# A change to a kernel

A Trainium2 kernel in Tile for eight cores. Each change is traced through the code before it is run; then its result is given, and at the end why.

## The inputs

From the reference program:

~~~python
kernel_name = 'mk_rec_standalone_d1_rec_c916c6'
_drawn_inputs = setup_float32
def setup_float32(seed: int = 0):
    np.random.seed(seed)
    _w = jnp.asarray
    def _rec_inputs():
        import jax
        import jax.numpy as jnp
        _rk = jax.random.key(0)
        r_embedded_features = -0.000611745 + 1.00059 * jax.random.normal(jax.random.fold_in(_rk, 1), (1024, 39, 16), jnp.float32)
        return r_embedded_features
    r_embedded_features = _rec_inputs()
    def _L0_rec_setup():
        import jax, jax.numpy as jnp
        import numpy as np
        B, F0, D = (4096, 39, 16)
        CIN = [128, 128, 128]
        def _cin_layer(X0, Xi, W, b):
            H = W.shape[0]
            F0_, Fi = (X0.shape[1], Xi.shape[1])
            Wr = W.reshape(H, F0_, Fi)
            return jnp.einsum('hjk,bjd,bkd->bhd', Wr, X0, Xi) + b[None, :, None]
        key = jax.random.key(0)
        ks = jax.random.split(key, 4)
        x = jax.random.normal(ks[0], (B, F0, D), dtype=jnp.float32)
        fields = [F0] + CIN
        inp = {'embedded_features': x}
        for i in range(len(CIN)):
            cin = F0 * fields[i]
            cout = fields[i + 1]
            kw = jax.random.fold_in(ks[1], i)
            inp[f'W{i}'] = jax.random.normal(kw, (cout, cin), dtype=jnp.float32) / np.sqrt(cin)
            inp[f'b{i}'] = jnp.zeros((cout,), dtype=jnp.float32)
        return inp
    _L0_rec_all = _L0_rec_setup()
    _L0_rec_in = {k: v for k, v in _L0_rec_all.items() if k in ('W0', 'b0', 'W1', 'b1', 'W2', 'b2', )}
    del _L0_rec_all
    return {
        "r_embedded_features": r_embedded_features,
        "L0_rec_W0": _L0_rec_in["W0"],
        "L0_rec_b0": _L0_rec_in["b0"],
        "L0_rec_W1": _L0_rec_in["W1"],
        "L0_rec_b1": _L0_rec_in["b1"],
        "L0_rec_W2": _L0_rec_in["W2"],
        "L0_rec_b2": _L0_rec_in["b2"],
    }
def setup_float32(seed=0):
    import zlib
    import numpy as np
    out = dict(_drawn_inputs(seed))
    spreads = {'L0_rec_b0': (0.0, 0.1), 'L0_rec_b1': (0.0, 0.1), 'L0_rec_b2': (0.0, 0.1)}
    factors = {}
    for name, (base, spread) in spreads.items():
        noise = np.random.default_rng([zlib.crc32(name.encode()), seed]).standard_normal(out[name].shape)
        drawn = base * np.exp(spread * noise) if base else spread * noise
        out[name] = jnp.asarray(drawn.astype(out[name].dtype))
    for name, factor in factors.items():
        out[name] = (out[name] * factor).astype(out[name].dtype)
    return out
def setup_inputs():
    return {k: jnp.asarray(v).astype(jnp.bfloat16) for k, v in setup_float32(0).items()}
~~~

## The kernel

This version passes the check below.

~~~python
from contextlib import ExitStack
import concourse.bass as bass
from concourse import mybir
from concourse.masks import make_identity
BF = mybir.dt.bfloat16
F32 = mybir.dt.float32
ACTF = mybir.ActivationFunctionType
MULT = mybir.AluOpType.mult
ADD = mybir.AluOpType.add
ET = mybir.EngineType
AXX = mybir.AxisListType.X
F = 39
D = 16
H = 128
P = 128
NB = [16, 32, 32, 32, 16]
NC = len(NB)
B0 = [sum(NB[:c]) for c in range(NC)]
BL = B0[-1]
XR = 59
def input_shard_spec():
    return {"r_embedded_features": (("core_a", "core_b", "hbm"), None, None)}
def view(ap, dims, off=0, parts=None, p0=0):
    p = ap.ap[0]
    return bass.AP(ap.tensor, ap.offset + p0 * p[0] + off, [[p[0], parts or p[1]]] + [list(x) for x in dims])
def kernel(tc, ins, outs):
    nc = tc.nc
    x0 = ins["r_embedded_features"]
    w0, w1, w2 = (ins["L0_rec_W%d" % i] for i in range(3))
    b0, b1, b2 = (ins["L0_rec_b%d" % i] for i in range(3))
    out = outs[0]
    with (
        tc.tile_pool(name="const", bufs=1) as cst,
        tc.tile_pool(name="zp", bufs=3) as zp,
        tc.tile_pool(name="bp", bufs=2) as bp,
        tc.tile_pool(name="ps", bufs=2, space=bass.MemoryType.PSUM) as ps,
        tc.tile_pool(name="ps1", bufs=1, space=bass.MemoryType.PSUM) as ps1,
        tc.tile_pool(name="dr", bufs=1, space=bass.MemoryType.DRAM) as dr,
        ExitStack() as ms,
    ):
        ms.enter_context(tc.manual_schedule(engines={ET.PE, ET.DVE, ET.Activation, ET.SP}))
        def ctile(shape, dt, name):
            return cst.tile(shape, dt, name=name)
        xn = ctile([P, XR, D], BF, "xn")
        wb = ctile([P, 58, F], BF, "wb")
        w1n = ctile([P, F * H], BF, "w1n")
        w2n = ctile([P, F * H], BF, "w2n")
        bb = ctile([P, 3], BF, "bb")
        b2r = ctile([1, H], BF, "b2r")
        w0v = w0[:, :].rearrange("h (j k) -> h j k", j=F)
        def load_w1(a, b):
            nc.sync.dma_start(out=w1n[:, a * H:b * H], in_=w1[:, a * H:b * H])
        nc.sync.dma_start(out=xn[:, 0:F, :], in_=x0[:, :, :])
        nc.scalar.dma_start(out=xn[:, F:XR, :], in_=x0[:, 0:XR - F, :])
        nc.sync.dma_start(out=wb[:, 0:F, :], in_=w0v)
        nc.scalar.dma_start(out=wb[:, F:58, :], in_=w0v[:, 0:58 - F, :])
        ident = ctile([P, P], BF, "ident")
        make_identity(nc, ident[:])
        for i, b in enumerate((b0, b1, b2)):
            nc.gpsimd.dma_start(out=bb[:, i:i + 1], in_=b[:].unsqueeze(1))
        nc.gpsimd.dma_start(out=b2r[:], in_=b2[:].unsqueeze(0))
        load_w1(36, 39)
        load_w1(0, 12)
        load_w1(12, 24)
        sel = ctile([XR, 8, 3, F], BF, "sel")
        nc.vector.tensor_copy(out=sel[:, 7, :, :], in_=view(ident[:], [[0, 3], [1, F]], 0, parts=XR))
        nc.vector.tensor_copy(out=sel[:, 0:7, :, :], in_=view(ident[:], [[3, 7], [1, 3], [1, F]], 0, parts=XR))
        rsel = ctile([P, 4, 4, 32], BF, "rsel")
        for r in range(4):
            nc.vector.tensor_copy(out=rsel[:, r, :, :], in_=view(ident[:], [[0, 4], [4, 32]], r))
        mask = ctile([P, 8], F32, "mask")
        nc.vector.tensor_reduce(out=mask[:], in_=ident[:].rearrange("p (b d) -> p b d", d=D), axis=AXX, op=ADD)
        xq = ctile([P, 16, 40], BF, "xq")
        nc.vector.memset(xq[:, :, 39:40], 1.0)
        ones = ctile([1, P], BF, "ones")
        nc.vector.memset(ones[:], 16.0)
        xt = ctile([XR, 2048], BF, "xt")
        xs = dr.tile([XR, 2048], BF, name="xs")
        tps = []
        for half in range(2):
            tp = ps.tile([XR, 8, P], BF, name="tp", tag="t")
            for d in range(8):
                nc.tensor.transpose(tp[:, d, :], xn[:, :, half * 8 + d], ident[:])
            tps.append(tp)
        def xt_evac(eng, half, ba, bb_):
            dst = xt[:, ba * D:bb_ * D].rearrange("p (b d) -> p d b", d=D)[:, half * 8:half * 8 + 8, :]
            src = tps[half][:, :, ba:bb_]
            if eng == 0:
                nc.scalar.copy(out=dst, in_=src)
            else:
                nc.vector.tensor_copy(out=dst, in_=src)
        e0 = NB[0]
        xt_evac(0, 0, 0, e0)
        xt_evac(0, 1, 0, e0)
        nc.sync.dma_start(out=xs[:, 0:e0 * D], in_=xt[:, 0:e0 * D])
        wa = ctile([P, F, 58], BF, "wa")
        nc.vector.tensor_copy(out=wa[:, :, 0:F], in_=wb[:, 0:F, :])
        nc.vector.tensor_copy(out=wa[:, :, F:58], in_=wb[:, 0:F, 0:58 - F])
        nc.vector.memset(view(wb[:], [[F + 1, F]]), 0.0)
        ws = ctile([P, 7, 3, F], BF, "ws")
        w0t = ctile([117, 7, H], BF, "w0t")
        def w0_add(a, b):
            ns = 3 if b < 7 else 2
            nc.vector.tensor_tensor(out=ws[:, a:b, 0:ns, :], in0=view(wa[:], [[3, b - a], [1, ns], [59, F]], 3 * a),
                                    in1=view(wb[:], [[3 * F, b - a], [F, ns], [F + 1, F]], 3 * F * a), op=ADD)
        def w0_tr(a, b):
            tpw = ps1.tile([117, 4, H], BF, name="tpw", tag="res")
            m = 117 if b < 7 else 78
            for t in range(a, b):
                nc.tensor.transpose(tpw[0:m, t - a, :], view(ws[:], [[1, m]], t * 117), ident[:])
            nc.scalar.copy(out=w0t[0:m, a:b, :], in_=tpw[0:m, 0:b - a, :])
        bf = ctile([P, 3], F32, "bf")
        w0_add(0, 4)
        w0_add(4, 6)
        w0_add(6, 7)
        nc.vector.tensor_copy(out=bf[:], in_=bb[:])
        b2x = ctile([P, 1], F32, "b2x")
        nc.vector.tensor_scalar_mul(out=b2x[:], in0=bf[:, 2:3], scalar1=16.0)
        ar = ctile([117, 2048], BF, "ar")
        xsv = xs[:, :]
        XW = xsv.ap[0][0]
        def xsrc(dims, off):
            return bass.AP(xsv.tensor, xsv.offset + off, [list(x) for x in dims])
        def load_bt(c):
            n, o = NB[c] * D, B0[c] * D
            bt = bp.tile([117, 7, n], BF, name="bt", tag="bt")
            for s in range(3):
                nt = 7 if s < 2 else 6
                nc.sync.dma_start(out=bt[s * F:(s + 1) * F, 0:nt, :], in_=xsrc([[XW, F], [3 * XW, nt], [1, n]], o + s * XW))
            return bt
        def load_xr_nat(c):
            n, o = NB[c] * D, B0[c] * D
            xr = bp.tile([P, 12, n], BF, name="xr", tag="xr")
            nc.sync.dma_start(out=xr[:, 9:12, :], in_=xsrc([[0, 128], [XW, 3], [1, n]], o + 36 * XW))
            return xr
        def load_xr(c, xr, ga, gb, eng=None):
            n, o = NB[c] * D, B0[c] * D
            for j in range(4):
                (eng or nc.sync).dma_start(out=xr[32 * j:32 * j + 32, ga:gb, :],
                                           in_=xsrc([[0, 32], [4 * XW, gb - ga], [1, n]], o + (4 * ga + j) * XW))
        w1t = ctile([P, F, H], BF, "w1t")
        w2t = ctile([P, F, H], BF, "w2t")
        def prep_w(dst, i0, srcs):
            for q in range(0, len(srcs), 8):
                n = min(8, len(srcs) - q)
                tpw = ps.tile([P, 8, H], BF, name="tpw2", tag="t")
                for i in range(n):
                    nc.tensor.transpose(tpw[:, i, :], srcs[q + i], ident[:])
                nc.scalar.copy(out=dst[:, i0 + q:i0 + q + n, :], in_=tpw[:, 0:n, :])
        def w1g(g):
            return [view(w1n[:], [[4, 128]], 4 * g * H + r) for r in range(4)]
        x1 = ctile([P, 2048], BF, "x1")
        def l1_mm(acc, z, m, a, b):
            for t in range(a, b):
                nc.tensor.matmul(acc[:], lhsT=w0t[0:m, t, :], rhs=z[0:m, t - a, :], start=(t == 0), stop=(t == 6))
        def l1_first():
            c, n, o = 0, NB[0] * D, 0
            acc = ps1.tile([P, n], F32, name="acc1", tag="acc1")
            sp = []
            ap_ = ps.tile([117, n], F32, name="selp", tag="g")
            nc.tensor.matmul(ap_[:], lhsT=view(sel[:], [[1, 117]], 7 * 117), rhs=xt[:, 0:n], start=True, stop=True)
            nc.scalar.copy(out=ar[:, 0:n], in_=ap_[:])
            for q in range(4):
                a, b = 2 * q, min(2 * q + 2, 7)
                m = 117 if b < 7 else 78
                bq = ps.tile([117, 2, n], F32, name="selp", tag=("acc2", "g")[q % 2])
                for t in range(a, b):
                    nc.tensor.matmul(bq[0:m, t - a, :], lhsT=view(sel[:], [[1, m]], t * 117), rhs=xt[:, 0:n],
                                     start=True, stop=True)
                z = ctile([117, 2, n], BF, "z0%d" % q)
                nc.vector.tensor_tensor(out=z[0:m, 0:b - a, :], in0=bq[0:m, 0:b - a, :],
                                        in1=view(ar[:], [[0, b - a], [1, n]], 0, parts=m), op=MULT)
                sp.append((z, m, a, b))
            xt_evac(1, 0, e0, P)
            w0_tr(0, 4)
            xt_evac(0, 1, e0, P)
            prep_w(w1t, 36, [view(w1n[:], [[1, 128]], j * H) for j in (36, 37, 38)])
            w0_tr(4, 6)
            w0_tr(6, 7)
            prep_w(w1t, 0, w1g(0) + w1g(1))
            for z, m, a, b in sp:
                l1_mm(acc, z, m, a, b)
            nc.scalar.activation(out=x1[:, 0:n], in_=acc[:], func=ACTF.Identity, bias=bf[:, 0:1])
            xk = bp.tile([P, 4, n], BF, name="xk", tag="xk")
            for h in range(2):
                rp = ps.tile([P, 2, n], F32, name="rp", tag="g")
                for r in range(2):
                    nc.tensor.matmul(rp[:, r, :], lhsT=view(rsel[:], [[1, 128]], (2 * h + r) * 128), rhs=x1[:, 0:n],
                                     start=True, stop=True)
                nc.scalar.copy(out=xk[:, 2 * h:2 * h + 2, :], in_=rp[:])
            return xk
        def layer1(c, bt):
            n, o = NB[c] * D, B0[c] * D
            acc = ps1.tile([P, n], F32, name="acc1", tag="acc1")
            for a, b in ((0, 6), (6, 7)):
                m = 117 if b < 7 else 78
                z = zp.tile([P, b - a, n], BF, name="z", tag="z")
                nc.vector.tensor_tensor(out=z[0:m, :, :], in0=bt[0:m, a:b, :],
                                        in1=view(ar[:], [[0, b - a], [1, n]], o, parts=m), op=MULT)
                l1_mm(acc, z, m, a, b)
            nc.scalar.activation(out=x1[:, o:o + n], in_=acc[:], func=ACTF.Identity, bias=bf[:, 0:1])
            xd = dr.tile([P, n], BF, name="xd%d" % c)
            nc.sync.dma_start(out=xd[:, :], in_=x1[:, o:o + n])
            xk = bp.tile([P, 4, n], BF, name="xk", tag="xk")
            for j in range(4):
                nc.sync.dma_start(out=xk[32 * j:32 * j + 32, :, :], in_=xd[:, :].rearrange("(q r) n -> q r n", r=4))
            return xk
        x2 = ctile([P, 2048], BF, "x2")
        x2t = ctile([P, 16, P], BF, "x2t")
        G = ctile([P, 40, P], BF, "G")
        def l2_nat(c, acc, xr):
            n, o = NB[c] * D, B0[c] * D
            z = zp.tile([P, 3, n], BF, name="z", tag="z")
            nc.vector.tensor_tensor(out=z[:], in0=xr[:, 9:12, :], in1=view(x1[:], [[0, 3], [1, n]], o), op=MULT)
            for i in range(3):
                nc.tensor.matmul(acc[:], lhsT=w1t[:, 36 + i, :], rhs=z[:, i, :], start=(i == 0), stop=False)
        def l2_unit(c, acc, xr, xk, r, ga, gb, last=False):
            n = NB[c] * D
            z = zp.tile([P, gb - ga, n], BF, name="z", tag="z")
            nc.vector.tensor_tensor(out=z[:], in0=xr[:, ga:gb, :], in1=view(xk[:], [[0, gb - ga], [1, n]], r * n), op=MULT)
            for g in range(ga, gb):
                nc.tensor.matmul(acc[:], lhsT=w1t[:, 4 * g + r, :], rhs=z[:, g - ga, :], start=False,
                                 stop=(last and g == gb - 1))
        def l2_end(c, acc):
            n, o = NB[c] * D, B0[c] * D
            nc.scalar.activation(out=x2[:, o:o + n], in_=acc[:], func=ACTF.Identity, bias=bf[:, 1:2])
        bd = ctile([P, 16, 8, 40], BF, "bd")
        def prep_bd_x():
            tpx = ps.tile([P, 16, 40], BF, name="tpx", tag="t")
            for t in range(16):
                nc.tensor.transpose(tpx[:, t, 0:F], xt[0:F, t * 128:(t + 1) * 128], ident[0:F, 0:F])
            nc.scalar.copy(out=xq[:, :, 0:F], in_=tpx[:, :, 0:F])
        def prep_bd(a, b_):
            for b in range(a, b_):
                nc.scalar.activation(out=bd[:, :, b, :], in_=xq[:], func=ACTF.Copy, scale=mask[:, b:b + 1])
        def gram_t(c):
            nt, t0 = NB[c] // 8, B0[c] // 8
            tpx = ps.tile([P, nt, P], BF, name="tpg", tag="t")
            for i in range(nt):
                nc.tensor.transpose(tpx[:, i, :], x2[:, (t0 + i) * 128:(t0 + i + 1) * 128], ident[:])
            nc.scalar.copy(out=x2t[:, t0:t0 + nt, :], in_=tpx[:])
        def gram_g(c):
            nt, t0 = NB[c] // 8, B0[c] // 8
            for i in range(nt):
                t = t0 + i
                gp = ps.tile([P, 8, 40], F32, name="gp", tag="g")
                nc.tensor.matmul(gp[:], lhsT=x2t[:, t, :], rhs=bd[:, t, :, :], start=True, stop=True)
                dst = G[:, :, t * 8:t * 8 + 8].rearrange("p j b -> p b j")
                if c == NC - 1 and i % 2 == 1:
                    nc.vector.tensor_copy(out=dst, in_=gp[:])
                else:
                    nc.scalar.copy(out=dst, in_=gp[:])
        def gather(src, w, name):
            every = ctile([P, 8, w], BF, name)
            with tc.collective(replica_groups=[list(range(8))], shared_outs=[every[:]], sems=1) as cc:
                (recv,) = cc.sems
                inc = cc.remote_dma_broadcast_einops(every[:], src, remote_sem=recv, repeat="R p f -> S p R f")
                cc.wait_inc(recv, inc, acquire=[every[:]])
            return every
        outv = out[:, :].rearrange("(r b) h -> b r h", r=8)
        xr = {0: load_xr_nat(0)}
        load_xr(0, xr[0], 0, 3)
        xk = {0: l1_first()}
        prep_w(w1t, 8, w1g(2))
        load_w1(24, 36)
        load_xr(0, xr[0], 3, 6)
        nc.sync.dma_start(out=xs[:, e0 * D:2048], in_=xt[:, e0 * D:2048])
        load_xr(0, xr[0], 6, 9)
        acc = ps.tile([P, NB[0] * D], F32, name="acc2", tag="acc2")
        l2_nat(0, acc, xr[0])
        for r in range(4):
            l2_unit(0, acc, xr[0], xk[0], r, 0, 3)
        prep_w(w1t, 12, w1g(3) + w1g(4))
        prep_w(w1t, 20, w1g(5))
        for s in range(3):
            nc.sync.dma_start(out=ar[s * F:(s + 1) * F, e0 * D:2048], in_=xsrc([[XW, F], [1, 2048 - e0 * D]], e0 * D))
        bt = load_bt(1)
        xr[1] = load_xr_nat(1)
        load_xr(1, xr[1], 0, 9)
        for r in range(4):
            l2_unit(0, acc, xr[0], xk[0], r, 3, 6)
        prep_w(w1t, 24, w1g(6) + w1g(7))
        prep_w(w1t, 32, w1g(8))
        xk[1] = layer1(1, bt)
        for r in range(4):
            l2_unit(0, acc, xr[0], xk[0], r, 6, 9, r == 3)
        l2_end(0, acc)
        prep_bd_x()
        prep_bd(0, 8)
        bt = load_bt(2)
        w2s = [view(w2n[:], [[1, 128]], j * H) for j in range(F)]
        for c in range(1, NC):
            acc = ps.tile([P, NB[c] * D], F32, name="acc2", tag="acc2")
            l2_nat(c, acc, xr[c])
            gram_t(c - 1)
            if c + 1 < NC:
                xr[c + 1] = load_xr_nat(c + 1)
                load_xr(c + 1, xr[c + 1], 0, 9)
            l2_unit(c, acc, xr[c], xk[c], 0, 0, 9)
            if c + 1 < NC:
                xk[c + 1] = layer1(c + 1, bt)
                if c + 2 < NC:
                    bt = load_bt(c + 2)
            gram_g(c - 1)
            if c == 1:
                nc.sync.dma_start(out=w2n[:], in_=w2[:, :])
            l2_unit(c, acc, xr[c], xk[c], 1, 0, 9)
            if c == 2:
                prep_w(w2t, 0, w2s[0:24])
            if c == 3:
                prep_w(w2t, 24, w2s[24:39])
            if c == NC - 1:
                rb = ctile([P, 2, H], BF, "rb")
                nc.vector.memset(rb[96:P, :, :], 0.0)
                r2p = ps1.tile([P, H], F32, name="r2p", tag="res")
                nc.tensor.matmul(r2p[0:BL, :], lhsT=ones[:, 0:BL], rhs=b2r[:], start=True, stop=False)
                for j in range(F):
                    nc.tensor.matmul(r2p[0:BL, :], lhsT=G[:, j, 0:BL], rhs=w2t[:, j, :], start=False, stop=(j == F - 1))
                nc.scalar.copy(out=rb[0:BL, 1, :], in_=r2p[0:BL, :])
                r1p = ps1.tile([P, H], F32, name="r1p", tag="res")
                nc.tensor.matmul(r1p[0:BL, :], lhsT=G[:, 39, 0:BL], rhs=ident[:], start=True, stop=True)
                nc.scalar.copy(out=rb[0:BL, 0, :], in_=r1p[0:BL, :])
                eb = gather(rb[:].rearrange("p l h -> p (l h)"), 2 * H, "eb")
            l2_unit(c, acc, xr[c], xk[c], 2, 0, 9)
            if c == NC - 2:
                r0p = ps1.tile([P, H], F32, name="r0p", tag="res")
                for d in range(D):
                    nc.tensor.matmul(r0p[:], lhsT=view(x1[:], [[D, 128]], d), rhs=ident[:], start=(d == 0), stop=(d == D - 1))
                r0 = ctile([P, H], BF, "r0")
                nc.scalar.copy(out=r0[:], in_=r0p[:])
                ea = gather(r0[:], H, "ea")
                nc.sync.dma_start(out=outv[:, :, 0:H], in_=ea[:])
            if c < NC - 1:
                l2_unit(c, acc, xr[c], xk[c], 3, 0, 9, True)
            else:
                l2_unit(c, acc, xr[c], xk[c], 3, 0, 5)
                l2_unit(c, acc, xr[c], xk[c], 3, 5, 7)
                l2_unit(c, acc, xr[c], xk[c], 3, 7, 9, True)
            l2_end(c, acc)
        nc.sync.dma_start(out=outv[0:BL, :, H:3 * H], in_=eb[0:BL, :, :])
        c = NC - 1
        gram_t(c)
        gram_g(c)
        nb = NB[c]
        rc = ctile([P, 2, nb], BF, "rc")
        nc.vector.tensor_copy(out=rc[:, 0, :], in_=G[:, 39, BL:P])
        rp = ps1.tile([P, nb], F32, name="rl", tag="res")
        for j in range(F):
            nc.tensor.matmul(rp[:], lhsT=w2t[:, j, :], rhs=G[:, j, BL:P], start=(j == 0), stop=(j == F - 1))
        nc.scalar.activation(out=rc[:, 1, :], in_=rp[:], func=ACTF.Identity, bias=b2x[:])
        ec = gather(rc[:].rearrange("p l b -> p (l b)"), 2 * nb, "ec")
        fin = ctile([8 * nb, 2, H], BF, "fin")
        fp = ps.tile([8 * nb, 2, H], BF, name="fp", tag="t")
        ecc = ctile([P, 2, 8, nb], BF, "ecc")
        nc.vector.tensor_copy(out=ecc[:], in_=ec[:].rearrange("p r (l b) -> p l r b", l=2))
        for l in range(2):
            nc.tensor.transpose(fp[:, l, :], ecc[:, l, :, :].rearrange("p r b -> p (r b)"), ident[:])
        nc.scalar.copy(out=fin[:], in_=fp[:])
        for r in range(8):
            (nc.sync if r % 2 else nc.scalar).dma_start(
                out=out[r * P + BL:(r + 1) * P, H:3 * H], in_=fin[r * nb:(r + 1) * nb, :, :].rearrange("b l h -> b (l h)"))
~~~

## The check

Each version is built for the chip and then run in the instruction-level simulator with its race detector on. The run must end, and the outputs must be finite and agree with the reference within bounds. A version can fail by a data race, a semaphore race, a deadlock, NaN or inf, wrong values, a read of memory that it has not written, or a refusal by the build. The simulator fills memory that was never written with NaN and refuses most reads of bytes that still belong to an earlier tile. Tile gives a tile its slot at its first write; tiles of one tag take their slots in the order in which the code first writes them, while other ready work may be reordered; a deadlock over slots is found when the kernel is built.

## Change 1, to the kernel above

~~~diff
--- before.py
+++ after.py
@@ -13,7 +13,7 @@
 D = 16
 H = 128
 P = 128
-NB = [16, 32, 32, 32, 16]
+NB = [24, 32, 32, 32, 8]
 NC = len(NB)
 B0 = [sum(NB[:c]) for c in range(NC)]
 BL = B0[-1]
@@ -56,24 +56,37 @@
         nc.scalar.dma_start(out=wb[:, F:58, :], in_=w0v[:, 0:58 - F, :])
         ident = ctile([P, P], BF, "ident")
         make_identity(nc, ident[:])
+        load_w1(36, 39)
+        load_w1(0, 12)
         for i, b in enumerate((b0, b1, b2)):
             nc.gpsimd.dma_start(out=bb[:, i:i + 1], in_=b[:].unsqueeze(1))
         nc.gpsimd.dma_start(out=b2r[:], in_=b2[:].unsqueeze(0))
-        load_w1(36, 39)
-        load_w1(0, 12)
+        b1r = ctile([1, H], BF, "b1r")
+        nc.gpsimd.dma_start(out=b1r[:], in_=b1[:].unsqueeze(0))
         load_w1(12, 24)
+        wz = ctile([P, 512], BF, "wz")
+        nc.vector.memset(wz[:], 0.0)
+        def warm(k, n=512):
+            wp = ps1.tile([P, 512], F32, name="wp", tag="res")
+            for _ in range(k):
+                nc.tensor.matmul(wp[:, 0:n], lhsT=wz[:, 0:P], rhs=wz[:, 0:n], start=True, stop=True)
+        warm(5)
         sel = ctile([XR, 8, 3, F], BF, "sel")
         nc.vector.tensor_copy(out=sel[:, 7, :, :], in_=view(ident[:], [[0, 3], [1, F]], 0, parts=XR))
         nc.vector.tensor_copy(out=sel[:, 0:7, :, :], in_=view(ident[:], [[3, 7], [1, 3], [1, F]], 0, parts=XR))
         rsel = ctile([P, 4, 4, 32], BF, "rsel")
-        for r in range(4):
-            nc.vector.tensor_copy(out=rsel[:, r, :, :], in_=view(ident[:], [[0, 4], [4, 32]], r))
         mask = ctile([P, 8], F32, "mask")
-        nc.vector.tensor_reduce(out=mask[:], in_=ident[:].rearrange("p (b d) -> p b d", d=D), axis=AXX, op=ADD)
         xq = ctile([P, 16, 40], BF, "xq")
-        nc.vector.memset(xq[:, :, 39:40], 1.0)
         ones = ctile([1, P], BF, "ones")
-        nc.vector.memset(ones[:], 16.0)
+        one1 = ctile([1, P], BF, "one1")
+        bf = ctile([P, 3], F32, "bf")
+        b2x = ctile([P, 1], F32, "b2x")
+        def small_consts():
+            nc.vector.tensor_reduce(out=mask[:], in_=ident[:].rearrange("p (b d) -> p b d", d=D), axis=AXX, op=ADD)
+            nc.vector.memset(xq[:, :, 39:40], 1.0)
+            nc.vector.memset(ones[:], 16.0)
+            nc.vector.memset(one1[:], 1.0)
+            nc.vector.tensor_scalar_mul(out=b2x[:], in0=bf[:, 2:3], scalar1=16.0)
         xt = ctile([XR, 2048], BF, "xt")
         xs = dr.tile([XR, 2048], BF, name="xs")
         tps = []
@@ -105,17 +118,15 @@
                                     in1=view(wb[:], [[3 * F, b - a], [F, ns], [F + 1, F]], 3 * F * a), op=ADD)
         def w0_tr(a, b):
             tpw = ps1.tile([117, 4, H], BF, name="tpw", tag="res")
-            m = 117 if b < 7 else 78
             for t in range(a, b):
+                m = 117 if t < 6 else 78
                 nc.tensor.transpose(tpw[0:m, t - a, :], view(ws[:], [[1, m]], t * 117), ident[:])
-            nc.scalar.copy(out=w0t[0:m, a:b, :], in_=tpw[0:m, 0:b - a, :])
-        bf = ctile([P, 3], F32, "bf")
+            nc.scalar.copy(out=w0t[0:78, a:b, :], in_=tpw[0:78, 0:b - a, :])
+            b = min(b, 6)
+            nc.scalar.copy(out=w0t[64:117, a:b, :], in_=tpw[64:117, 0:b - a, :])
         w0_add(0, 4)
         w0_add(4, 6)
         w0_add(6, 7)
-        nc.vector.tensor_copy(out=bf[:], in_=bb[:])
-        b2x = ctile([P, 1], F32, "b2x")
-        nc.vector.tensor_scalar_mul(out=b2x[:], in0=bf[:, 2:3], scalar1=16.0)
         ar = ctile([117, 2048], BF, "ar")
         xsv = xs[:, :]
         XW = xsv.ap[0][0]
@@ -124,6 +135,8 @@
         def load_bt(c):
             n, o = NB[c] * D, B0[c] * D
             bt = bp.tile([117, 7, n], BF, name="bt", tag="bt")
+            for s in range(3):
+                nc.sync.dma_start(out=ar[s * F:(s + 1) * F, o:o + n], in_=xsrc([[XW, F], [1, n]], o))
             for s in range(3):
                 nt = 7 if s < 2 else 6
                 nc.sync.dma_start(out=bt[s * F:(s + 1) * F, 0:nt, :], in_=xsrc([[XW, F], [3 * XW, nt], [1, n]], o + s * XW))
@@ -153,41 +166,44 @@
         def l1_mm(acc, z, m, a, b):
             for t in range(a, b):
                 nc.tensor.matmul(acc[:], lhsT=w0t[0:m, t, :], rhs=z[0:m, t - a, :], start=(t == 0), stop=(t == 6))
+        def rep_x1(c):
+            n, o = NB[c] * D, B0[c] * D
+            xk = bp.tile([P, 4, n], BF, name="xk", tag="xk")
+            for r in range(4):
+                rp = ps.tile([P, n], F32, name="rp", tag="g")
+                nc.tensor.matmul(rp[:], lhsT=view(rsel[:], [[1, 128]], r * 128), rhs=x1[:, o:o + n], start=True, stop=True)
+                nc.scalar.copy(out=xk[:, r, :], in_=rp[:])
+            return xk
+        def x1_evac(c, acc):
+            n, o = NB[c] * D, B0[c] * D
+            nc.scalar.activation(out=x1[:, o:o + n], in_=acc[:], func=ACTF.Identity, bias=bf[:, 0:1])
         def l1_first():
-            c, n, o = 0, NB[0] * D, 0
+            n = NB[0] * D
             acc = ps1.tile([P, n], F32, name="acc1", tag="acc1")
-            sp = []
             ap_ = ps.tile([117, n], F32, name="selp", tag="g")
             nc.tensor.matmul(ap_[:], lhsT=view(sel[:], [[1, 117]], 7 * 117), rhs=xt[:, 0:n], start=True, stop=True)
             nc.scalar.copy(out=ar[:, 0:n], in_=ap_[:])
-            for q in range(4):
-                a, b = 2 * q, min(2 * q + 2, 7)
-                m = 117 if b < 7 else 78
-                bq = ps.tile([117, 2, n], F32, name="selp", tag=("acc2", "g")[q % 2])
-                for t in range(a, b):
-                    nc.tensor.matmul(bq[0:m, t - a, :], lhsT=view(sel[:], [[1, m]], t * 117), rhs=xt[:, 0:n],
-                                     start=True, stop=True)
-                z = ctile([117, 2, n], BF, "z0%d" % q)
-                nc.vector.tensor_tensor(out=z[0:m, 0:b - a, :], in0=bq[0:m, 0:b - a, :],
-                                        in1=view(ar[:], [[0, b - a], [1, n]], 0, parts=m), op=MULT)
-                sp.append((z, m, a, b))
+            zs = []
+            for t in range(7):
+                m = 117 if t < 6 else 78
+                bq = ps.tile([117, n], F32, name="selp", tag=("acc2", "g")[t % 2])
+                nc.tensor.matmul(bq[0:m, :], lhsT=view(sel[:], [[1, m]], t * 117), rhs=xt[:, 0:n], start=True, stop=True)
+                z = ctile([117, n], BF, "z0%d" % t)
+                nc.vector.tensor_tensor(out=z[0:m, :], in0=bq[0:m, :], in1=ar[0:m, 0:n], op=MULT)
+                zs.append((z, m))
+                if t == 3:
+                    w0_tr(0, 4)
+                if t == 5:
+                    w0_tr(4, 7)
+            nc.vector.tensor_copy(out=bf[:], in_=bb[:])
+            for r in range(4):
+                nc.scalar.copy(out=rsel[:, r, :, :], in_=view(ident[:], [[0, 4], [4, 32]], r))
+            for t, (z, m) in enumerate(zs):
+                nc.tensor.matmul(acc[:], lhsT=w0t[0:m, t, :], rhs=z[0:m, :], start=(t == 0), stop=(t == 6))
+            x1_evac(0, acc)
             xt_evac(1, 0, e0, P)
-            w0_tr(0, 4)
+            xk = rep_x1(0)
             xt_evac(0, 1, e0, P)
-            prep_w(w1t, 36, [view(w1n[:], [[1, 128]], j * H) for j in (36, 37, 38)])
-            w0_tr(4, 6)
-            w0_tr(6, 7)
-            prep_w(w1t, 0, w1g(0) + w1g(1))
-            for z, m, a, b in sp:
-                l1_mm(acc, z, m, a, b)
-            nc.scalar.activation(out=x1[:, 0:n], in_=acc[:], func=ACTF.Identity, bias=bf[:, 0:1])
-            xk = bp.tile([P, 4, n], BF, name="xk", tag="xk")
-            for h in range(2):
-                rp = ps.tile([P, 2, n], F32, name="rp", tag="g")
-                for r in range(2):
-                    nc.tensor.matmul(rp[:, r, :], lhsT=view(rsel[:], [[1, 128]], (2 * h + r) * 128), rhs=x1[:, 0:n],
-                                     start=True, stop=True)
-                nc.scalar.copy(out=xk[:, 2 * h:2 * h + 2, :], in_=rp[:])
             return xk
         def layer1(c, bt):
             n, o = NB[c] * D, B0[c] * D
@@ -198,7 +214,9 @@
                 nc.vector.tensor_tensor(out=z[0:m, :, :], in0=bt[0:m, a:b, :],
                                         in1=view(ar[:], [[0, b - a], [1, n]], o, parts=m), op=MULT)
                 l1_mm(acc, z, m, a, b)
-            nc.scalar.activation(out=x1[:, o:o + n], in_=acc[:], func=ACTF.Identity, bias=bf[:, 0:1])
+            x1_evac(c, acc)
+            if c == 1:
+                return rep_x1(c)
             xd = dr.tile([P, n], BF, name="xd%d" % c)
             nc.sync.dma_start(out=xd[:, :], in_=x1[:, o:o + n])
             xk = bp.tile([P, 4, n], BF, name="xk", tag="xk")
@@ -208,19 +226,23 @@
         x2 = ctile([P, 2048], BF, "x2")
         x2t = ctile([P, 16, P], BF, "x2t")
         G = ctile([P, 40, P], BF, "G")
+        def l2_mm(c, acc, k, z, start, stop):
+            a, b = (w1t[:, k, :], z) if c < NC - 1 else (z, w1t[:, k, :])
+            nc.tensor.matmul(acc[:], lhsT=a, rhs=b, start=start, stop=stop)
         def l2_nat(c, acc, xr):
             n, o = NB[c] * D, B0[c] * D
             z = zp.tile([P, 3, n], BF, name="z", tag="z")
             nc.vector.tensor_tensor(out=z[:], in0=xr[:, 9:12, :], in1=view(x1[:], [[0, 3], [1, n]], o), op=MULT)
+            if c == NC - 1:
+                nc.tensor.matmul(acc[:], lhsT=one1[:], rhs=b1r[:], start=True, stop=False)
             for i in range(3):
-                nc.tensor.matmul(acc[:], lhsT=w1t[:, 36 + i, :], rhs=z[:, i, :], start=(i == 0), stop=False)
+                l2_mm(c, acc, 36 + i, z[:, i, :], c < NC - 1 and i == 0, False)
         def l2_unit(c, acc, xr, xk, r, ga, gb, last=False):
             n = NB[c] * D
             z = zp.tile([P, gb - ga, n], BF, name="z", tag="z")
             nc.vector.tensor_tensor(out=z[:], in0=xr[:, ga:gb, :], in1=view(xk[:], [[0, gb - ga], [1, n]], r * n), op=MULT)
             for g in range(ga, gb):
-                nc.tensor.matmul(acc[:], lhsT=w1t[:, 4 * g + r, :], rhs=z[:, g - ga, :], start=False,
-                                 stop=(last and g == gb - 1))
+                l2_mm(c, acc, 4 * g + r, z[:, g - ga, :], False, last and g == gb - 1)
         def l2_end(c, acc):
             n, o = NB[c] * D, B0[c] * D
             nc.scalar.activation(out=x2[:, o:o + n], in_=acc[:], func=ACTF.Identity, bias=bf[:, 1:2])
@@ -251,48 +273,54 @@
                 else:
                     nc.scalar.copy(out=dst, in_=gp[:])
         def gather(src, w, name):
-            every = ctile([P, 8, w], BF, name)
+            every = ctile([src.shape[0], 8, w], BF, name)
             with tc.collective(replica_groups=[list(range(8))], shared_outs=[every[:]], sems=1) as cc:
                 (recv,) = cc.sems
                 inc = cc.remote_dma_broadcast_einops(every[:], src, remote_sem=recv, repeat="R p f -> S p R f")
                 cc.wait_inc(recv, inc, acquire=[every[:]])
             return every
         outv = out[:, :].rearrange("(r b) h -> b r h", r=8)
+        load_w1(24, 36)
         xr = {0: load_xr_nat(0)}
-        load_xr(0, xr[0], 0, 3)
+        load_xr(0, xr[0], 0, 4)
         xk = {0: l1_first()}
-        prep_w(w1t, 8, w1g(2))
-        load_w1(24, 36)
-        load_xr(0, xr[0], 3, 6)
         nc.sync.dma_start(out=xs[:, e0 * D:2048], in_=xt[:, e0 * D:2048])
-        load_xr(0, xr[0], 6, 9)
+        load_xr(0, xr[0], 4, 9)
+        prep_w(w1t, 36, [view(w1n[:], [[1, 128]], j * H) for j in (36, 37, 38)])
+        prep_w(w1t, 0, w1g(0) + w1g(1))
+        prep_w(w1t, 8, w1g(2) + w1g(3))
+        bt = load_bt(1)
+        xr[1] = load_xr_nat(1)
+        load_xr(1, xr[1], 0, 4)
+        load_xr(1, xr[1], 4, 9)
         acc = ps.tile([P, NB[0] * D], F32, name="acc2", tag="acc2")
         l2_nat(0, acc, xr[0])
-        for r in range(4):
-            l2_unit(0, acc, xr[0], xk[0], r, 0, 3)
-        prep_w(w1t, 12, w1g(3) + w1g(4))
-        prep_w(w1t, 20, w1g(5))
-        for s in range(3):
-            nc.sync.dma_start(out=ar[s * F:(s + 1) * F, e0 * D:2048], in_=xsrc([[XW, F], [1, 2048 - e0 * D]], e0 * D))
-        bt = load_bt(1)
-        xr[1] = load_xr_nat(1)
-        load_xr(1, xr[1], 0, 9)
-        for r in range(4):
-            l2_unit(0, acc, xr[0], xk[0], r, 3, 6)
+        small_consts()
+        l2_unit(0, acc, xr[0], xk[0], 0, 0, 4)
+        l2_unit(0, acc, xr[0], xk[0], 1, 0, 4)
+        prep_w(w1t, 16, w1g(4) + w1g(5))
+        l2_unit(0, acc, xr[0], xk[0], 2, 0, 4)
+        prep_bd_x()
+        l2_unit(0, acc, xr[0], xk[0], 3, 0, 4)
         prep_w(w1t, 24, w1g(6) + w1g(7))
         prep_w(w1t, 32, w1g(8))
+        l2_unit(0, acc, xr[0], xk[0], 0, 4, 9)
+        l2_unit(0, acc, xr[0], xk[0], 1, 4, 9)
+        prep_bd(0, 2)
         xk[1] = layer1(1, bt)
-        for r in range(4):
-            l2_unit(0, acc, xr[0], xk[0], r, 6, 9, r == 3)
+        bt = load_bt(2)
+        l2_unit(0, acc, xr[0], xk[0], 2, 4, 9)
+        l2_unit(0, acc, xr[0], xk[0], 3, 4, 9, True)
         l2_end(0, acc)
-        prep_bd_x()
-        prep_bd(0, 8)
-        bt = load_bt(2)
         w2s = [view(w2n[:], [[1, 128]], j * H) for j in range(F)]
         for c in range(1, NC):
             acc = ps.tile([P, NB[c] * D], F32, name="acc2", tag="acc2")
+            if c == NC - 1:
+                rb = ctile([P, 2, H], BF, "rb")
             l2_nat(c, acc, xr[c])
             gram_t(c - 1)
+            if c == 1:
+                prep_bd(2, 8)
             if c + 1 < NC:
                 xr[c + 1] = load_xr_nat(c + 1)
                 load_xr(c + 1, xr[c + 1], 0, 9)
@@ -310,8 +338,6 @@
             if c == 3:
                 prep_w(w2t, 24, w2s[24:39])
             if c == NC - 1:
-                rb = ctile([P, 2, H], BF, "rb")
-                nc.vector.memset(rb[96:P, :, :], 0.0)
                 r2p = ps1.tile([P, H], F32, name="r2p", tag="res")
                 nc.tensor.matmul(r2p[0:BL, :], lhsT=ones[:, 0:BL], rhs=b2r[:], start=True, stop=False)
                 for j in range(F):
@@ -320,7 +346,7 @@
                 r1p = ps1.tile([P, H], F32, name="r1p", tag="res")
                 nc.tensor.matmul(r1p[0:BL, :], lhsT=G[:, 39, 0:BL], rhs=ident[:], start=True, stop=True)
                 nc.scalar.copy(out=rb[0:BL, 0, :], in_=r1p[0:BL, :])
-                eb = gather(rb[:].rearrange("p l h -> p (l h)"), 2 * H, "eb")
+                eb = gather(rb[0:BL].rearrange("p l h -> p (l h)"), 2 * H, "eb")
             l2_unit(c, acc, xr[c], xk[c], 2, 0, 9)
             if c == NC - 2:
                 r0p = ps1.tile([P, H], F32, name="r0p", tag="res")
@@ -336,26 +362,23 @@
                 l2_unit(c, acc, xr[c], xk[c], 3, 0, 5)
                 l2_unit(c, acc, xr[c], xk[c], 3, 5, 7)
                 l2_unit(c, acc, xr[c], xk[c], 3, 7, 9, True)
-            l2_end(c, acc)
+            if c < NC - 1:
+                l2_end(c, acc)
+            else:
+                nc.scalar.copy(out=x2t[:, 15, :], in_=acc[:])
         nc.sync.dma_start(out=outv[0:BL, :, H:3 * H], in_=eb[0:BL, :, :])
         c = NC - 1
-        gram_t(c)
         gram_g(c)
         nb = NB[c]
-        rc = ctile([P, 2, nb], BF, "rc")
-        nc.vector.tensor_copy(out=rc[:, 0, :], in_=G[:, 39, BL:P])
         rp = ps1.tile([P, nb], F32, name="rl", tag="res")
         for j in range(F):
             nc.tensor.matmul(rp[:], lhsT=w2t[:, j, :], rhs=G[:, j, BL:P], start=(j == 0), stop=(j == F - 1))
-        nc.scalar.activation(out=rc[:, 1, :], in_=rp[:], func=ACTF.Identity, bias=b2x[:])
-        ec = gather(rc[:].rearrange("p l b -> p (l b)"), 2 * nb, "ec")
-        fin = ctile([8 * nb, 2, H], BF, "fin")
-        fp = ps.tile([8 * nb, 2, H], BF, name="fp", tag="t")
-        ecc = ctile([P, 2, 8, nb], BF, "ecc")
-        nc.vector.tensor_copy(out=ecc[:], in_=ec[:].rearrange("p r (l b) -> p l r b", l=2))
-        for l in range(2):
-            nc.tensor.transpose(fp[:, l, :], ecc[:, l, :, :].rearrange("p r b -> p (r b)"), ident[:])
-        nc.scalar.copy(out=fin[:], in_=fp[:])
-        for r in range(8):
-            (nc.sync if r % 2 else nc.scalar).dma_start(
-                out=out[r * P + BL:(r + 1) * P, H:3 * H], in_=fin[r * nb:(r + 1) * nb, :, :].rearrange("b l h -> b (l h)"))
+        rc = ctile([P, nb], BF, "rc")
+        nc.scalar.activation(out=rc[:], in_=rp[:], func=ACTF.Identity, bias=b2x[:])
+        fp = ps.tile([nb, 2, H], BF, name="fp", tag="t")
+        nc.tensor.transpose(fp[:, 0, :], G[:, 39, BL:P], ident[:])
+        nc.tensor.transpose(fp[:, 1, :], rc[:], ident[:])
+        rl = ctile([nb, 2, H], BF, "rl2")
+        nc.scalar.copy(out=rl[:], in_=fp[:])
+        ec = gather(rl[:].rearrange("p l h -> p (l h)"), 2 * H, "ec")
+        nc.sync.dma_start(out=outv[BL:P, :, H:3 * H], in_=ec[:])
~~~

### Trace

1. The hunks in order.
- `NB` becomes 24, 32, 32, 32, 8, so `B0` = 0, 24, 56, 88, 120 and `BL` = 120.
- `load_w1` calls move ahead of the bias DMAs; new `b1r`, `wz`, `one1`; `warm(5)` writes `wp` in PSUM tag `res`.
- The fills of `rsel`, `mask`, `xq`, `ones`, `bf`, `b2x` move later.
- `w0_tr` takes mixed heights and evacuates in two pieces.
- `load_bt` now loads its own slice of `ar`.
- `l1_first` works one tile at a time (tags `acc2`, `g`); `rep_x1` serves chunks 0 and 1.
- `l2_mm` swaps operands for chunk 4 and adds a bias matmul.
- `gather` sizes itself by `src.shape[0]`.
- The main order is regrouped as 0:4 and 4:9.
- `rb` loses its memset and is sent as `rb[0:BL]`.
- The tail drops `gram_t(4)` and transposes before the last gather.

2. Sizes. Chunk 0 has n = 384, so `acc1`, `bq` and `acc2` take 1536 bytes each, under one 2 KiB bank. The tags are `t`, `g`, `acc2` with two banks each and `res`, `acc1` with one: 8 banks, all used, none over. `wp` is 512 fp32, exactly a bank. The SBUF growth is `wz` 1024, the seven `z0` tiles 5376 against 4096, the wider third gather, and some small rows. The constants come to about 119 KB, `bp` to 47104 and `zp` to 27648: roughly 194 KB of about 213 KB, over 18 KB free.

3. Does `warm` read unwritten memory or hold `res`? `nc.vector.memset(wz[:], 0.0)` precedes it. `wp` is never read, so its slot is free once the five matmuls end; `tpw` follows on the same engine. No cycle.

4. `w0_tr(0, 4)`: all four tiles transpose 117 rows. The copies take rows 0:78 and 64:117. `w0_tr(4, 7)`: t = 4, 5 write 117 rows, t = 6 writes 78; the first copy reads 0:78 of three tiles, all written. Then `b = min(b, 6)` gives 6, and rows 64:117 of two tiles are read. Rows 64 to 77 are written twice with equal values, both by ScalarE, whose queue is strict FIFO according to the Trainium skill; Tile tracks the overlap as well. The start at partition 64 is a quadrant boundary with 53 rows. Every byte read is written.

5. `l1_first` slots. PE order: `ap_` (g), bq0 (acc2), bq1 (g), bq2 (acc2), bq3 (g, needs `ap_` copied), `w0_tr(0,4)`, bq4 (acc2, needs z of bq0), bq5 (g, needs z of bq1), `w0_tr(4,7)`, bq6 (acc2, needs z of bq2). ScalarE copies `ar` first, then the `tpw` pieces; VectorE makes z0 to z6 after the `w0_add` calls. Each needed predecessor stands earlier on its own queue. `acc` is first written after all seven z. For t = 6, m = 78 agrees in `bq`, `ar`, `z` and `w0t`. The multiply has one PSUM input, which VectorE allows.

6. Do both `t` slots block something while `tps` lives? The second evacuations are now at the end of `l1_first`, and the first `prep_w` comes after `xk = {0: l1_first()}`. In between only `res`, `g`, `acc2` and `acc1` are used. `xt_evac(1, 0, e0, P)` is on VectorE behind the `bf` copy, the other on ScalarE behind the `rep_x1` copies. That closes the slot question.

7. Moved fills against first reads. `bf` is copied before `x1_evac(0, acc)`. `rsel` is filled by ScalarE before `rep_x1(0)`. `small_consts()` fills `mask`, column 39 of `xq`, `ones`, `one1` and `b2x` before `prep_bd_x` and `prep_bd(0, 2)`; `b2x` reads a filled `bf`. `prep_bd(2, 8)` precedes `gram_g(0)` at c = 1. No read precedes its writer.

8. `rep_x1`: `rsel[:, r, j, q]` is `ident[:, 4q + r]`, so partition 32j + q gets x1 row 4q + r, the same row that the `"(q r) n -> q r n"` loads give. `rp` at n = 512 is one bank. Chunk 1 takes the second `xk` slot while chunk 0 lives; chunk 2 needs slot 0, freed by `l2_unit(0, ..., 3, 4, 9, True)` before the loop.

9. `ar` and the SP order. `load_bt(1)` fills columns 384 to 895, `load_bt(2)` 896 to 1407, 3 fills 1408 to 1919, 4 fills 1920 to 2047; 0 to 383 come from `ap_`. In the loop c = 1 calls 3 and c = 2 calls 4, so all are covered before `layer1`. The store of `xs[:, e0 * D:2048]` stands before `load_bt(1)` and waits for the evacuations. `xr` slot 0 is needed again at c = 1, after chunk 0's last unit. No wait points forward.

10. Weights. Groups 0:4 use `w1t` 0 to 15: `prep_w` fills 36..38, 0..7, 8..15 before them. 16..23, 24..31 and 32..35 precede the 4:9 units. `w1n` columns 24 to 36 are loaded before any use. The start flag is on `l2_nat` i = 0, the stop on r = 3, g = 8.

11. Chunk 4. `acc` is [128, 128]. `one1` against `b1r` with start puts b1[h] on every (b d) row; then `i == 0` gets start False, and each matmul adds z.T times `w1t`. Result is [(b d), h], the layout `gram_t` would give, copied to `x2t[:, 15, :]`. Here `B0[4] // 8` = 15 and nt = 1, so `gram_g(4)` reads exactly that row. Nothing else reads `x2` for chunk 4.

12. Gathers. Without the memset, is some of `rb` sent unwritten? Rows 0 to 119 are written in both halves, and only `rb[0:BL]` is sent; `eb` has 120 partitions and the store reads 120. The wait on `recv` still acquires all of `every`. Whether the broadcast helper accepts 120 or 8 partitions is not in the printed lines, and the Trainium skill does not say; its DMA page gives a k and a full count of 16 for any partition count.

13. Tail. `rp` is [h, 8] with bias `b2x`; `rc` is written whole. The two transposes write `fp` [8, 2, 128] in bf16, dense and even, so the two-slot rule for narrow transposes is kept. `ec` [8, 8, 256] matches `outv[BL:P, :, H:3 * H]`: rows 120 to 127 of eight cores. With `eb` and `ea` the output is covered once.

14. Weighing. No ordering, slot or value fault came out. The riskiest new access is the send of `rb[0:BL]` without its padding, closed by the copies into `rb[0:BL, 1, :]` and `rb[0:BL, 0, :]` and by `every` taking `src.shape[0]`. The remaining doubt is a helper's rule on partition counts. The forecast is that the version passes.

Verdict before the run: it passes the check (chance of passing: 77 in 100).

### Result

The version passed the check.

## Why change 1 passed

A near version read memory that it had not written, or went out of bounds:

~~~text
concourse.bass_interp.WorkerFailure: Worker process crashed during simulation: 1 (exit code 1), 2 (exit code 1), 3 (exit code 1), 4 (exit code 1), 5 (exit code 1), 6 (exit code 1), 7 (exit code 1), 8 (exit code 1)
Worker 1 raised RuntimeError: Attempt to read data for sbuf tensor w1t_188 (id: 28) accessed memory that's uninitialized
(The other workers' errors are in this exception's `raised`, and on stderr.)
~~~

From that version to this one:

~~~diff
--- before.py
+++ after.py
@@ -304,6 +304,6 @@
         l2_unit(0, acc, xr[0], xk[0], 3, 0, 4)
         prep_w(w1t, 24, w1g(6) + w1g(7))
+        prep_w(w1t, 32, w1g(8))
         l2_unit(0, acc, xr[0], xk[0], 0, 4, 9)
-        prep_w(w1t, 32, w1g(8))
         l2_unit(0, acc, xr[0], xk[0], 1, 4, 9)
         prep_bd(0, 2)
~~~

One place that is easily broken is the moved weight preparation. `l2_mm(c, acc, 4 * g + r, ...)` reads `w1t[:, k, :]`, so a unit over groups 4:9 with r = 0 reads blocks 16, 20, 24, 28 and 32, and the four r values together read 16 to 35. Blocks 32 to 35 come only from `prep_w(w1t, 32, w1g(8))`.

In the passing version that call stands before `l2_unit(0, acc, xr[0], xk[0], 0, 4, 9)`, and the calls for 16 to 23 and 24 to 31 stand earlier still. Tile then has a written block for the matmul to wait on.

The near version placed the same call one line later, after the r = 0 unit. At g = 8 that unit's matmul took `w1t` block 32 before any line had written it. A dependency is made from accesses already traced, so a later write cannot supply an earlier read. The message agrees: tensor `w1t_188` "accessed memory that's uninitialized". It does not name the reading instruction, but moving that call past the r = 0 unit is the only difference, and of blocks 32 to 35 that unit reads only block 32.

The rule comes from the code's order and the check: a matmul's read needs an earlier writer of those bytes. The earlier units read only groups 0:4, that is blocks 0 to 15, filled by `prep_w(w1t, 0, ...)` and `prep_w(w1t, 8, ...)`.

The trace in hindsight. Step 10 decided it for the `w1t` risk: it lists the blocks used by groups 0:4 and states that "16..23, 24..31 and 32..35 precede the 4:9 units", which is exactly the order the near version broke. Step 14 ranked the send of `rb[0:BL]` as riskiest instead; the near run shows that the weight order has a margin of one line.

No step's conclusion is false. One detail of step 1 is: it credits the bias matmul to `l2_mm`, while the diff adds it in `l2_nat`; step 11 still traces its effect correctly.

Step 12 left open whether the broadcast helper accepts 120 or 8 partitions; the pass settles that for the builder and the simulator, not for the chip.

To carry over. When weight preparation is interleaved with the units that consume it, compute the block indices each unit reads, here `4 * g + r` up to its last group, and check that every call writing one of them stands before that unit.
